# A change to a kernel

A Trainium2 kernel in Tile for eight cores. Each change is traced through the code before it is run; then its result is given, and at the end why.

## The inputs

From the reference program:

~~~python
kernel_name = 'mk_rec_standalone_d1_rec_r8_745814'
_drawn_inputs = setup_float32
def setup_float32(seed: int=0):
    np.random.seed(seed)
    _w = jnp.asarray
    def _rec_inputs():
        import jax
        import jax.numpy as jnp
        _rk = jax.random.key(0)
        r_x0 = -0.000292821 + 1.00034 * jax.random.normal(jax.random.fold_in(_rk, 1), (512, 32, 64), jnp.float32)
        return r_x0
    r_x0 = _rec_inputs()
    def _L0_rec_setup():
        import jax, jax.numpy as jnp
        import numpy as np
        B, M, D = (256, 32, 64)
        SIZES = (128, 128, 128)
        def _cin(x0, Ws, bs):
            h = x0
            outs = []
            n = len(Ws)
            for i in range(n):
                H = h.shape[1]
                Wk = Ws[i].reshape(Ws[i].shape[0], H, M)
                xk = jax.nn.relu(jnp.einsum('bhd,bmd,ohm->bod', h, x0, Wk) + bs[i][None, :, None])
                if i != n - 1:
                    half = xk.shape[1] // 2
                    outs.append(xk[:, :half])
                    h = xk[:, half:]
                else:
                    outs.append(xk)
            return jnp.concatenate([o.sum(axis=-1) for o in outs], axis=1)
        key = jax.random.key(0)
        ks = jax.random.split(key, 7)
        x0 = jax.random.normal(ks[0], (B, M, D), dtype=jnp.float32)
        inp = {'x0': x0}
        prev = M
        for i, s in enumerate(SIZES):
            inp[f'W{i + 1}'] = jax.random.normal(ks[1 + 2 * i], (s, prev * M), dtype=jnp.float32) * 0.05
            inp[f'b{i + 1}'] = jnp.zeros((s,), dtype=jnp.float32)
            prev = s // 2 if i != len(SIZES) - 1 else s
        return inp
    _L0_rec_all = _L0_rec_setup()
    _L0_rec_in = {k: v for k, v in _L0_rec_all.items() if k in ('W1', 'b1', 'W2', 'b2', 'W3', 'b3')}
    del _L0_rec_all
    return {'r_x0': r_x0, 'L0_rec_W1': _L0_rec_in['W1'], 'L0_rec_b1': _L0_rec_in['b1'], 'L0_rec_W2': _L0_rec_in['W2'], 'L0_rec_b2': _L0_rec_in['b2'], 'L0_rec_W3': _L0_rec_in['W3'], 'L0_rec_b3': _L0_rec_in['b3']}
def setup_float32(seed=0):
    import zlib
    import numpy as np
    out = dict(_drawn_inputs(seed))
    spreads = {'L0_rec_b1': (0.0, 0.34), 'L0_rec_b2': (0.0, 0.398), 'L0_rec_b3': (0.0, 0.358)}
    factors = {}
    for name, (base, spread) in spreads.items():
        noise = np.random.default_rng([zlib.crc32(name.encode()), seed]).standard_normal(out[name].shape)
        drawn = base * np.exp(spread * noise) if base else spread * noise
        out[name] = jnp.asarray(drawn.astype(out[name].dtype))
    for name, factor in factors.items():
        out[name] = (out[name] * factor).astype(out[name].dtype)
    return out
def setup_inputs():
    return {k: jnp.asarray(v).astype(jnp.bfloat16) for k, v in setup_float32(0).items()}
~~~

## The kernel

This version passes the check below.

~~~python
import concourse.bass as bass
from concourse import mybir
from concourse.masks import make_identity
BF = mybir.dt.bfloat16
F32 = mybir.dt.float32
ALU = mybir.AluOpType
ACT = mybir.ActivationFunctionType
AX = mybir.AxisListType
NCH = 8
CW = 512
def input_shard_spec():
    cores = ("core_a", "core_b", "hbm")
    return {"r_x0": (cores, None, None), "L0_rec_W2": (cores, None), "L0_rec_W3": (cores, None)}
def view(t, off, dims):
    base = t[:]
    return bass.AP(base.tensor, base.offset + off, [list(base.ap[0])] + [list(d) for d in dims])
def kernel(tc, ins, outs):
    nc = tc.nc
    with (
        tc.sbuf_pool(name="const", bufs=1) as cp,
        tc.sbuf_pool(name="bp", bufs=4) as bp,
        tc.sbuf_pool(name="b1p", bufs=3) as b1p,
        tc.sbuf_pool(name="zp", bufs=9) as zp,
        tc.sbuf_pool(name="zgp", bufs=10) as zgp,
        tc.sbuf_pool(name="ap", bufs=3) as ap_,
        tc.psum_pool(name="psb", bufs=8) as psb,
        tc.tile_pool(name="dram", bufs=1, space=bass.MemoryType.DRAM) as dp,
        tc.manual_schedule(),
        nc.allow_low_precision(reason="bf16 operands; sums are fp32 inside, stored at output precision"),
    ):
        body(tc, nc, ins, outs, cp, bp, b1p, zp, zgp, ap_, psb, dp)
def body(tc, nc, ins, outs, cp, bp, b1p, zp, zgp, ap_, psb, dp):
    x, out = ins["r_x0"], outs[0]
    W1, W2, W3 = ins["L0_rec_W1"], ins["L0_rec_W2"], ins["L0_rec_W3"]
    xt = x[:, :, :].rearrange("b m d -> m b d")
    xm = dp.tile([48, 4096], BF, name="xm")
    b01 = [cp.tile([128, 4, CW], BF, name=f"b01_{c}") for c in range(2)]
    xr01 = cp.tile([32, 2, CW], BF, name="xr01")
    xr0 = cp.tile([128, 2, CW], BF, name="xr0")
    xr1 = cp.tile([128, 2, CW], BF, name="xr1")
    zr01 = cp.tile([128, 2, CW], BF, name="zr01")
    zr = cp.tile([128, 2, CW], BF, name="zr")
    w1 = cp.tile([128, 32, 32], BF, name="w1")
    wq = [cp.tile([64, 1024], BF, name=f"wq{i}") for i in range(2)]
    wmine = [cp.tile([128, 256], BF, name=f"wmine{i}") for i in range(2)]
    wall = [cp.tile([128, 8, 256], BF, name=f"wall{i}") for i in range(2)]
    every = [cp.tile([48, 8, 256], BF, name="every0"), cp.tile([16, 8, 256], BF, name="every1")]
    fins = [cp.tile([48, 256], BF, name="fin0"), cp.tile([16, 256], BF, name="fin1")]
    braw = cp.tile([128, 3], BF, name="braw")
    bias = cp.tile([128, 3], F32, name="bias")
    ident = cp.tile([128, 128], BF, name="ident")
    id2 = cp.tile([128, 64], BF, name="id2")
    E = cp.tile([128, 4, 128], BF, name="E")
    S = cp.tile([128, 4, 128], BF, name="S")
    xs = cp.tile([128, 2, CW], BF, name="xs")
    warm = cp.tile([128, CW], BF, name="warm")
    wx = cp.tile([128, 49, 48], BF, name="wx")
    V = cp.tile([128, 20, 32], BF, name="V")
    w1T = cp.tile([128, 5, 128], BF, name="w1T")
    w3c = cp.tile([128, 16, 128], BF, name="w3c")
    acc12 = cp.tile([128, 64], BF, name="acc12")
    acc3 = cp.tile([128, 64], BF, name="acc3")
    xmf = xm[:, :]
    def bd(v, d=64):
        return v.rearrange("m (b d) -> m b d", d=64)
    def xrows(row, dims, lo, n):
        return bass.AP(xmf.tensor, xmf.offset + row * 4096 + lo, [list(d) for d in dims] + [[1, n]])
    A2 = [None] * NCH
    A3 = [None] * NCH
    S12 = [None] * NCH
    B = [None] * NCH
    B1 = [None] * NCH
    P1 = [None] * NCH
    P2 = [None] * NCH
    Z1 = [None] * NCH
    Z2 = [None] * NCH
    Z3 = [None] * NCH
    def stage_x(lo, hi):
        b = slice(lo // 64, hi // 64)
        nc.sync.dma_start(out=bd(xm[0:32, lo:hi]), in_=xt[:, b])
        nc.sync.dma_start(out=bd(xm[32:48, lo:hi]), in_=xt[0:16, b])
    def load_l1(c, last=nc.sync):
        lo = c * CW
        b1 = b1p.tile([128, 4, CW], BF, name="b1")
        for t, (row, step) in enumerate(((0, 0), (1, 4), (1, 0), (3, 4))):
            (nc.sync if t < 3 else last).dma_start(
                out=b1[:, t], in_=xrows(row, [[step * 4096, 4], [4096, 32]], lo, CW)
            )
        B1[c] = b1
    def load_b(c, k=0, n=16):
        lo = c * CW
        if B[c] is None:
            B[c] = bp.tile([128, 16, CW], BF, name="b")
        step = min(n, 8)
        for k0 in range(k, k + n, step):
            for j in range(2):
                nc.sync.dma_start(
                    out=B[c][64 * j : 64 * j + 64, k0 : k0 + step],
                    in_=xrows(16 * j + k0, [[0, 64], [4096, step]], lo, CW),
                )
    sel = {}
    def sel_mm(c, ks):
        for k in ks:
            p = psb.tile([128, CW], F32, name="pb")
            nc.tensor.matmul(p[:], E[:, k], xs[:, c], start=True, stop=True)
            sel[c, k] = p
    def sel_cp(c, ks):
        for k in ks:
            nc.scalar.copy(out=B[c][:, k], in_=sel.pop((c, k))[:])
    def sel_b(c, ks):
        for k in ks:
            sel_mm(c, (k,))
            sel_cp(c, (k,))
    def rem_mm(c, g, zz):
        P1[c] = psb.tile([128, CW], F32, name="pb")
        rs = slice(32 * g, 32 * g + 32)
        nc.tensor.matmul(P1[c][:], w1T[rs, 4], zz, start=True, stop=False, tile_position=(32 * g, 0))
    def rem01(c, eng):
        eng.tensor_tensor(
            out=zr01[0:32, c], in0=xs[0:32, c], in1=xr01[:, c], op=ALU.mult
        )
    def load_xr(q, c, n):
        for xr, row in ((xr0, 0), (xr1, 16)):
            nc.sync.dma_start(out=xr[0 : 32 * n, q], in_=xrows(row, [[CW, n], [4096, 32]], c * CW, CW))
    def rem(q, n):
        nc.vector.tensor_tensor(
            out=zr[0 : 32 * n, q], in0=xr0[0 : 32 * n, q], in1=xr1[0 : 32 * n, q], op=ALU.mult
        )
    def rem_mms(q, c, n):
        for g in range(n):
            rem_mm(c + g, g, zr[32 * g : 32 * g + 32, q])
    def z1(c):
        z, b1 = zp.tile([128, 4, CW], BF, name="z"), B1[c]
        nc.vector.tensor_tensor(out=z[:, 0:3], in0=b1[:, 0:3], in1=b1[:, 1:4], op=ALU.mult)
        nc.vector.tensor_tensor(out=z[:, 3], in0=b1[:, 3], in1=b1[:, 0], op=ALU.mult)
        Z1[c] = z
    def l1(c, late=None):
        l1_mm(c, late)
        l1_act(c)
    def l1_mm(c, late=None):
        if late is not None:
            P1[c] = psb.tile([128, CW], F32, name="pb")
        p = P1[c]
        for i, t in enumerate(range(4)):
            nc.tensor.matmul(p[:], w1T[:, t], Z1[c][:, t], start=late is not None and i == 0, stop=late is None and i == 3)
        if late is not None:
            nc.tensor.matmul(p[:], w1T[:, 4], late, start=False, stop=True)
    def l1_act(c):
        p = P1[c]
        a2 = ap_.tile([128, CW], BF, name="a2")
        nc.scalar.activation(a2[0:64], p[64:128], ACT.Relu, bias=bias[64:128, 0:1])
        nc.scalar.activation(a2[64:128], p[64:128], ACT.Relu, bias=bias[64:128, 0:1])
        A2[c] = a2
    def s1(c):
        s12 = ap_.tile([128, CW], BF, name="s12")
        nc.scalar.activation(s12[0:64], P1[c][0:64], ACT.Relu, bias=bias[0:64, 0:1])
        S12[c] = s12
    def prod_v(c, a, ks):
        n, k = len(ks), ks[0]
        z = zp.tile([128, 4, CW], BF, name="z")
        nc.vector.tensor_tensor(
            out=z[:, 0:n], in0=a[:].unsqueeze(1).broadcast_to([128, n, CW]), in1=B[c][:, k : k + n], op=ALU.mult
        )
        return [(k + i, z[:, i]) for i in range(n)]
    def prod_g(c, a, k):
        zg = zgp.tile([128, CW], BF, name="zg")
        nc.gpsimd.tensor_tensor(out=zg[:], in0=a[:], in1=B[c][:, k], op=ALU.mult)
        return [(k, zg[:])]
    def prods(c, a, npool, low=False, mid={}):
        zs, zd = [], []
        kp = range(0, npool) if low else range(16 - npool, 16)
        lo, hi = (npool, 16) if low else (0, 16 - npool)
        for k in kp:
            zs += prod_g(c, a, k)
        for i, k in enumerate(range(lo, hi, 4)):
            zd += prod_v(c, a, range(k, min(k + 4, hi)))
            if i in mid:
                mid[i]()
        return zd + zs
    def macs(p, w, zz, between):
        for i, (k, z) in enumerate(zz):
            nc.tensor.matmul(p[:], wcols(w, k), z, start=i == 0, stop=i == 15)
            if i in between:
                between[i]()
    def l2(c, between={}, s=True):
        p = psb.tile([128, CW], F32, name="pb")
        P2[c] = p
        macs(p, 0, Z2[c], between)
        a3 = ap_.tile([128, CW], BF, name="a3")
        nc.scalar.activation(a3[0:64], p[64:128], ACT.Relu, bias=bias[64:128, 1:2])
        nc.scalar.activation(a3[64:128], p[64:128], ACT.Relu, bias=bias[64:128, 1:2])
        A3[c] = a3
        if s:
            s2(c)
    def s2(c):
        nc.scalar.activation(S12[c][64:128], P2[c][0:64], ACT.Relu, bias=bias[0:64, 1:2])
    def l3(c, between={}):
        p = psb.tile([128, CW], F32, name="pb")
        macs(p, 1, Z3[c], between)
        r = ap_.tile([128, CW], BF, name="r3")
        for b in range(8):
            nc.scalar.activation(
                r[:, 64 * b : 64 * b + 64], p[:, 64 * b : 64 * b + 64], ACT.Relu,
                bias=bias[:, 2:3], accum_out=acc3[:, 8 * c + b : 8 * c + b + 1],
            )
    def red(c):
        nc.vector.tensor_reduce(
            out=acc12[:, 8 * c : 8 * c + 8], in_=S12[c][:].rearrange("p (b d) -> p b d", d=64), axis=AX.X, op=ALU.add
        )
    def load_w(i, hq):
        W = (W2, W3)[i][:, :]
        nc.sync.dma_start(
            out=wq[i][32 * hq : 32 * hq + 32, 0:1023],
            in_=bass.AP(W.tensor, W.offset + 1024 * hq, [[1, 2], [2048, 16], [1, 1023]]),
        )
    def turn_w(i):
        for j in range(2):
            nc.vector.transpose(
                out=wmine[i][64 * j : 64 * j + 64].rearrange("p (o k s) -> p k s o", o=16, s=2),
                in_=view(wq[i], 16 * j, [[2, 8], [32, 32]]),
            )
    def send_w(cc, i):
        inc = cc.remote_dma_broadcast_einops(
            wall[i][:], wmine[i][:], remote_sem=cc.sems[2 + i], repeat="R p f -> S p R f"
        )
        cc.wait_inc(cc.sems[2 + i], inc, acquire=[wall[i][:]])
    def wcols(w, k):
        return wall[w][:].rearrange("p r f -> p (r f)")[:, k : k + 16 * 127 + 1 : 16]
    nc.sync.dma_start(out=bd(xs[0:32, 0]), in_=xt[:, 0:8])
    load_w(0, 0)
    load_w(0, 1)
    nc.sync.dma_start(out=bd(xs[0:32, 1]), in_=xt[:, 8:16])
    nc.scalar.preload_act_table(ACT.Relu)
    nc.sync.dma_start(out=bd(xm[0:32, 0:1024]), in_=xt[:, 0:16])
    for h in range(2):
        xr = xr01[16 * h : 16 * h + 16].rearrange("m c n -> m (c n)")
        nc.sync.dma_start(out=bd(xr), in_=xt[16 - 16 * h : 32 - 16 * h, 0:16])
    for i, n in enumerate(("L0_rec_b1", "L0_rec_b2", "L0_rec_b3")):
        nc.sync.dma_start(out=braw[:, i : i + 1], in_=ins[n][:].unsqueeze(1))
    nc.vector.memset(warm[:], 0.0)
    nc.vector.memset(xs[32:64], 0.0)
    nc.vector.memset(xs[64:128], 0.0)
    nc.vector.memset(S[:], 0.0)
    nc.gpsimd.memset(ident[:], 0.0)
    make_identity(nc, ident[:], nomemset=True)
    nc.gpsimd.memset(E[:], 0.0)
    nc.gpsimd.dma_start(out=w1[:], in_=W1[:, :])
    pw = psb.tile([128, CW], F32, name="pb")
    for _ in range(6):
        nc.tensor.matmul(pw[:], warm[:, 0:128], warm[:], start=True, stop=True)
    nc.vector.tensor_reduce(
        out=id2[:, 0:32], in_=ident[:].rearrange("p (r c) -> p c r", r=4), axis=AX.X, op=ALU.add
    )
    nc.vector.tensor_copy(out=id2[:, 32:64], in_=id2[:, 0:32])
    idb = id2[0:32, :]
    for t, (step, g) in enumerate(((1, 0), (2, 4))):
        nc.vector.tensor_copy(
            out=S[0:32, t:4:2].rearrange("p t (g i) -> p t g i", g=4),
            in_=bass.AP(idb.tensor, idb.offset + t, [list(idb.ap[0]), [step, 2], [g, 4], [1, 32]]),
        )
    turn_w(0)
    for c in range(2):
        nc.scalar.copy(out=zr01[32:64, c], in_=warm[32:64, :])
        nc.scalar.copy(out=zr01[64:128, c], in_=warm[64:128, :])
    shared = [every[0][:], every[1][:], wall[0][:], wall[1][:]]
    with tc.collective(replica_groups=[list(range(8))], shared_outs=shared, sems=4) as cc:
        src = ident[0:32, :]
        src = bass.AP(src.tensor, src.offset, [list(src.ap[0]), [1, 4], [16, 2], [0, 64]])
        nc.gpsimd.tensor_copy(out=E[0:32].rearrange("p k (j h) -> p k j h", j=2), in_=src)
        send_w(cc, 0)
        nc.gpsimd.tensor_copy(out=wx[:, 0:32, 32:48], in_=w1[:, :, 0:16])
        load_b(0, 4, 4)
        load_b(0, 8, 4)
        load_b(0, 12, 4)
        load_w(1, 0)
        load_w(1, 1)
        load_b(1, 8, 4)
        load_b(1, 12, 4)
        load_b(1, 4, 4)
        stage_x(1024, 2048)
        load_l1(2)
        load_xr(0, 2, 2)
        load_b(2)
        load_l1(3)
        load_b(3, 0, 8)
        stage_x(2048, 4096)
        load_b(3, 8, 8)
        ps = []
        for c in range(2):
            for t in range(4):
                p = psb.tile([128, CW], F32, name="pb")
                nc.tensor.matmul(p[:], S[:, t], xs[:, c], start=True, stop=True)
                ps.append(p)
        for t in range(4):
            nc.scalar.copy(out=b01[0][:, t], in_=ps[t][:])
        nc.scalar.copy(out=b01[1][:, 0], in_=ps[4][:])
        B1[0], B1[1] = b01
        nc.vector.tensor_copy(out=wx[:, 0:32, 0:32], in_=w1[:])
        nc.vector.tensor_copy(out=wx[:, 32:48, 0:32], in_=w1[:, 0:16, :])
        nc.vector.tensor_copy(out=wx[:, 32:48, 32:33], in_=w1[:, 0:16, 0:1])
        nc.vector.tensor_copy(out=wx[:, 32, 33:48], in_=w1[:, 0, 1:16])
        for t0, step, off, s0 in ((0, 384, 0, 1), (128, 128, 49, 0)):
            nc.vector.tensor_tensor(
                out=view(V, t0, [[step, 2], [32, 4], [1, 32]]),
                in0=view(wx, off + s0, [[2, 2], [4, 4], [49, 32]]),
                in1=view(wx, off + 48 * s0, [[96, 2], [192, 4], [49, 32]]),
                op=ALU.add,
            )
        nc.vector.tensor_copy(out=V[:, 4, :], in_=view(wx, 49, [[49, 32]]))
        nc.vector.tensor_copy(out=V[:, 16:20, :], in_=view(wx, 16, [[0, 4], [49, 32]]))
        z = zp.tile([128, 4, CW], BF, name="z")
        rem01(0, nc.gpsimd)
        rem01(1, nc.gpsimd)
        for t in range(4):
            nc.vector.tensor_tensor(out=z[:, t], in0=b01[0][:, t], in1=b01[0][:, (t + 1) % 4], op=ALU.mult)
        Z1[0] = z
        nc.vector.tensor_copy(out=bias[:], in_=braw[:])
        pt = psb.tile([128, 1024], BF, name="pb")
        for t in range(5):
            nc.tensor.transpose(
                pt[:, 128 * t : 128 * t + 128], V[:, 4 * t : 4 * t + 4, :].rearrange("p s i -> p (s i)"), ident[:]
            )
        nc.scalar.copy(out=w1T[:], in_=pt[:, 0:640].rearrange("p (t o) -> p t o", o=128))
        nc.scalar.copy(out=b01[1][:, 2], in_=ps[6][:])
        nc.vector.tensor_copy(out=b01[1][:, 1], in_=ps[5][:])
        nc.vector.tensor_copy(out=b01[1][:, 3], in_=ps[7][:])
        z1(1)
        sel_b(0, (0, 1))
        l1(0, late=zr01[:, 0])
        sel_b(0, (2, 3))
        sel_mm(1, (0, 1, 2))
        sel_cp(1, (0,))
        l1_mm(1, late=zr01[:, 1])
        l1_act(1)
        sel_cp(1, (1, 2))
        zP = [prod_g(0, A2[0], k) for k in (0, 1, 14, 15)]
        zB = prod_v(0, A2[0], range(4, 8))
        zC = prod_v(0, A2[0], range(8, 12))
        zA = prod_v(0, A2[0], (2, 3))
        zD = prod_v(0, A2[0], (12, 13))
        Z2[0] = zB + zP[0] + zC + zP[1] + zA + zD + zP[2] + zP[3]
        l2(0, {3: lambda: sel_b(1, (3,))}, s=False)
        s1(0)
        turn_w(1)
        zP = prod_g(1, A2[1], 13) + prod_g(1, A2[1], 14)
        send_w(cc, 1)
        zP += prod_g(1, A2[1], 15)
        zA = prod_v(1, A2[1], range(0, 4))
        zC = prod_v(1, A2[1], range(8, 12))
        zD = prod_v(1, A2[1], range(12, 13))
        zQ = sum((prod_g(0, A3[0], k) for k in range(12, 16)), [])
        zB = prod_v(1, A2[1], range(4, 8))
        Z2[1] = zA + zC + zD + zP + zB
        z3A = prod_v(0, A3[0], range(0, 4))
        l2(1, s=False)
        s2(0)
        s1(1)
        s2(1)
        z1(2)
        rem(0, 2)
        z3B = prod_v(0, A3[0], range(4, 8))
        z3C = prod_v(0, A3[0], range(8, 12))
        Z3[0] = z3A + z3B + z3C + zQ
        l3(0, {3: lambda: (rem_mms(0, 2, 2), l1(2))})
        s1(2)
        Z3[1] = prods(1, A3[1], 4)
        Z2[2] = prods(2, A2[2], 4, mid={0: lambda: z1(3)})
        l3(1, {11: lambda: l1(3)})
        l2(2)
        s1(3)
        red(0)
        red(1)
        load_l1(4)
        load_xr(1, 4, 4)
        load_b(4)
        Z2[3] = prods(3, A2[3], 4, low=True)
        z1(4)
        load_l1(5)
        l2(3)
        load_b(5)
        Z3[2] = prods(2, A3[2], 4, mid={0: lambda: rem(1, 4)})
        l3(2, {7: lambda: (rem_mms(1, 4, 4), l1(4))})
        s1(4)
        red(2)
        Z3[3] = prods(3, A3[3], 4)
        z1(5)
        l3(3, {11: lambda: l1(5)})
        s1(5)
        red(3)
        Z2[4] = prods(4, A2[4], 4, low=True)
        load_l1(6)
        l2(4)
        load_b(6)
        Z2[5] = prods(5, A2[5], 4, low=True)
        z1(6)
        load_l1(7)
        def fin_half(i, lo, n, which):
            pf = psb.tile([128, 1024], BF, name="pb")
            nc.tensor.transpose(pf[0:n, 0:128], (acc12, acc3)[which][:, lo : lo + n], ident[:])
            nc.vector.tensor_copy(out=fins[i][:, 128 * which : 128 * which + 128], in_=pf[0:n, 0:128])
        def last_l3(c):
            r = ap_.tile([128, CW], BF, name="r3")
            for lo, n in ((0, 256), (256, 128), (384, 64), (448, 64)):
                p = psb.tile([128, 256], F32, name="pb")
                for i, (k, z) in enumerate(Z3[c]):
                    nc.tensor.matmul(p[:, 0:n], w3c[:, k], z[:, lo : lo + n], start=i == 0, stop=i == 15)
                col = 8 * c + lo // 64
                if lo != 384:
                    for b in range(n // 64):
                        nc.scalar.activation(
                            r[:, lo + 64 * b : lo + 64 * b + 64], p[:, 64 * b : 64 * b + 64], ACT.Relu,
                            bias=bias[:, 2:3], accum_out=acc3[:, col + b : col + b + 1],
                        )
                else:
                    nc.vector.tensor_scalar(
                        out=r[:, lo : lo + n], in0=p[:, 0:n], scalar1=bias[:, 2:3], scalar2=0.0, op0=ALU.add, op1=ALU.max
                    )
                    nc.vector.tensor_reduce(
                        out=acc3[:, col : col + 1], in_=r[:, lo : lo + n].rearrange("p (b d) -> p b d", d=64),
                        axis=AX.X, op=ALU.add,
                    )
                if lo == 0:
                    fin_half(1, 48, 16, 0)
        def send(cc, i):
            inc = cc.remote_dma_broadcast_einops(
                every[i][:], fins[i][:], remote_sem=cc.sems[i], repeat="R p f -> S p R f"
            )
            cc.wait_inc(cc.sems[i], inc, acquire=[every[i][:]])
        def store(i, lo, n):
            nc.sync.dma_start(out=out[:, :].rearrange("(r p) f -> p r f", r=8)[lo : lo + n], in_=every[i][:])
        def period(p, between=None):
            Z3[p - 1] = prods(p - 1, A3[p - 1], 4)
            l2(p, {7: lambda: l1(p + 1)} if p + 1 < NCH else {})
            if p + 1 < NCH:
                s1(p + 1)
            if p == NCH - 1:
                between()
            if p + 1 < NCH:
                Z2[p + 1] = prods(p + 1, A2[p + 1], 4, low=True)
            if p + 2 < NCH:
                z1(p + 2)
            red(p - 1)
            if p + 2 < NCH:
                load_b(p + 2)
            if p < NCH - 1:
                w3copy(range(8 * (p - 5), 8 * (p - 5) + 4))
            l3(p - 1)
            if p < NCH - 1:
                w3copy(range(8 * (p - 5) + 4, 8 * (p - 5) + 8))
        def w3copy(ks):
            nc.scalar.copy(
                out=w3c[:, ks[0] : ks[0] + len(ks)],
                in_=view(wall[1], ks[0], [[1, len(ks)], [16, 128]]),
            )
        for p in range(5, NCH - 1):
            period(p)
        def early():
            fin_half(0, 0, 48, 0)
            fin_half(0, 0, 48, 1)
            send(cc, 0)
            store(0, 0, 48)
        period(NCH - 1, early)
        Z3[7] = prods(7, A3[7], 3)
        red(7)
        last_l3(7)
        fin_half(1, 48, 16, 1)
        send(cc, 1)
        store(1, 48, 16)
~~~

## The check

Each version is built for the chip and then run in the instruction-level simulator with its race detector on. The run must end, and the outputs must be finite and agree with the reference within bounds. A version can fail by a data race, a semaphore race, a deadlock, NaN or inf, wrong values, a read of memory that it has not written, or a refusal by the build. The simulator fills memory that was never written with NaN and refuses most reads of bytes that still belong to an earlier tile. Tile gives a tile its slot at its first write; tiles of one tag take their slots in the order in which the code first writes them, while other ready work may be reordered; a deadlock over slots is found when the kernel is built. The race detector takes semaphore waits and drains, with what follows from them, as order. Queue order serves between TensorE's matmuls and transposes, except in the row-tile case below; on another engine it does not order a compute instruction's write after an earlier compute instruction's read, whatever the distance. It also counts as data races, when nothing orders them, two engines on one PSUM bank and 32-partition quadrant, reads included; two matmuls from different row tiles of one tiling mode into one bank and quadrant; and two Pool instructions in which different Q7 cores both read or both write the same 16 partitions, the cores being counted from each operand's start partition. A wait on an engine's compute instruction covers its earlier compute instructions. Most reads of SBUF or PSUM bytes last written under another tensor's name are refused, padding included.

## Change 1, to the kernel above

~~~diff
--- before.py
+++ after.py
@@ -235,8 +235,8 @@
     for h in range(2):
         xr = xr01[16 * h : 16 * h + 16].rearrange("m c n -> m (c n)")
         nc.sync.dma_start(out=bd(xr), in_=xt[16 - 16 * h : 32 - 16 * h, 0:16])
-    for i, n in enumerate(("L0_rec_b1", "L0_rec_b2", "L0_rec_b3")):
-        nc.sync.dma_start(out=braw[:, i : i + 1], in_=ins[n][:].unsqueeze(1))
+    nc.sync.dma_start(out=braw[:, 0:1], in_=ins["L0_rec_b1"][:].unsqueeze(1))
+    stage_x(1024, 2048)
     nc.vector.memset(warm[:], 0.0)
     nc.vector.memset(xs[32:64], 0.0)
     nc.vector.memset(xs[64:128], 0.0)
@@ -272,12 +272,13 @@
         load_b(0, 4, 4)
         load_b(0, 8, 4)
         load_b(0, 12, 4)
+        for i, n in enumerate(("L0_rec_b2", "L0_rec_b3")):
+            nc.sync.dma_start(out=braw[:, i + 1 : i + 2], in_=ins[n][:].unsqueeze(1))
         load_w(1, 0)
         load_w(1, 1)
         load_b(1, 8, 4)
         load_b(1, 12, 4)
         load_b(1, 4, 4)
-        stage_x(1024, 2048)
         load_l1(2)
         load_xr(0, 2, 2)
         load_b(2)
@@ -314,7 +315,7 @@
         for t in range(4):
             nc.vector.tensor_tensor(out=z[:, t], in0=b01[0][:, t], in1=b01[0][:, (t + 1) % 4], op=ALU.mult)
         Z1[0] = z
-        nc.vector.tensor_copy(out=bias[:], in_=braw[:])
+        nc.vector.tensor_copy(out=bias[:, 0:1], in_=braw[:, 0:1])
         pt = psb.tile([128, 1024], BF, name="pb")
         for t in range(5):
             nc.tensor.transpose(
@@ -342,6 +343,7 @@
         l2(0, {3: lambda: sel_b(1, (3,))}, s=False)
         s1(0)
         turn_w(1)
+        nc.vector.tensor_copy(out=bias[:, 1:3], in_=braw[:, 1:3])
         zP = prod_g(1, A2[1], 13) + prod_g(1, A2[1], 14)
         send_w(cc, 1)
         zP += prod_g(1, A2[1], 15)
@@ -349,19 +351,19 @@
         zC = prod_v(1, A2[1], range(8, 12))
         zD = prod_v(1, A2[1], range(12, 13))
         zQ = sum((prod_g(0, A3[0], k) for k in range(12, 16)), [])
-        zB = prod_v(1, A2[1], range(4, 8))
-        Z2[1] = zA + zC + zD + zP + zB
+        zB = prod_v(1, A2[1], (4, 5)) + prod_v(1, A2[1], (6, 7))
+        Z2[1] = zA + zC + zD + zP[0:2] + zB + zP[2:3]
         z3A = prod_v(0, A3[0], range(0, 4))
         l2(1, s=False)
         s2(0)
         s1(1)
         s2(1)
+        z3B = prod_v(0, A3[0], range(4, 8))
+        z3C = prod_v(0, A3[0], range(8, 12))
         z1(2)
         rem(0, 2)
-        z3B = prod_v(0, A3[0], range(4, 8))
-        z3C = prod_v(0, A3[0], range(8, 12))
         Z3[0] = z3A + z3B + z3C + zQ
-        l3(0, {3: lambda: (rem_mms(0, 2, 2), l1(2))})
+        l3(0, {11: lambda: (rem_mms(0, 2, 2), l1(2))})
         s1(2)
         Z3[1] = prods(1, A3[1], 4)
         Z2[2] = prods(2, A2[2], 4, mid={0: lambda: z1(3)})
~~~

### Trace

1. The diff, in order.
   - Preamble: the loop of three `braw` loads becomes one load of `braw[:, 0:1]`, and `stage_x(1024, 2048)` moves here. It writes DRAM `xm` columns 1024..2047.
   - Collective block: loads of `braw[:, 1:2]` and `braw[:, 2:3]` are added after `load_b(0, 12, 4)`. The old `stage_x` line goes.
   - `bias[:] <- braw[:]` becomes `bias[:, 0:1] <- braw[:, 0:1]`.
   - A new `bias[:, 1:3] <- braw[:, 1:3]` stands after `turn_w(1)`.
   - `zB` of chunk 1 becomes two tiles of tag `z`, and `Z2[1]` is reordered.
   - `z3B`, `z3C` come before `z1(2)`, `rem(0, 2)`.
   - The callback in `l3(0)` moves from index 3 to 11. It touches tag `pb` and `P1[2]`, `P1[3]`.

2. `stage_x(1024, 2048)`. It makes two DMAs: `xm[0:32, 1024:2048]` from `xt[:, 16:32]`, and `xm[32:48, 1024:2048]` from `xt[0:16, 16:32]`. Does any reader come earlier? `load_b(0, ...)` reads from `lo = 0` and `load_b(1, ...)` from `lo = 512`, each 512 wide, so both end by column 1023. The first readers of 1024 and up are `load_l1(2)` and `load_xr(0, 2, 2)`, still after the write. The preamble's `xm[0:32, 0:1024]` write is disjoint. Tile's access tracking supplies the waits, so this move closes.

3. `braw`. Column 0 is loaded before `bias[:, 0:1]` is copied. Columns 1 and 2 are loaded inside the collective block, well before `bias[:, 1:3]` is copied, so every `braw` read follows its writer. `ins[n][:].unsqueeze(1)` is [128, 1], matching `braw[:, i + 1 : i + 2]` for i = 0, 1.

4. `bias` column 0. Its first readers are the activations in `l1_act(0)`, with `bias[64:128, 0:1]`. The copy of column 0 is emitted before the transposes of `V`, and `l1(0, ...)` comes after those. `s1(0)` reads `bias[0:64, 0:1]`, also later. This column is covered.

5. `bias` columns 1 and 2. Is each written before its first read? The order in the new code is:
   - `Z2[0] = zB + ...`
   - `l2(0, {3: ...}, s=False)`
   - `s1(0)`
   - `turn_w(1)`
   - `nc.vector.tensor_copy(out=bias[:, 1:3], in_=braw[:, 1:3])`

   `l2` is an ordinary function that emits at its call. With c = 0 it runs `macs(p, 0, Z2[0], between)`, 16 matmuls, then `nc.scalar.activation(a3[0:64], p[64:128], ACT.Relu, bias=bias[64:128, 1:2])` and the same for `a3[64:128]`. These do not depend on `s`, which guards only `s2(c)`. So two ScalarE instructions read `bias[64:128, 1:2]` before the only write to that column.

6. Could another line have written column 1 of `bias` earlier? `bias` comes from `cp.tile([128, 3], F32, name="bias")` in a pool with `bufs=1`, under its own name. Its only writers are the two `tensor_copy` lines. No memset covers it. The earlier write `bias[:, 0:1]` gives the tile its slot, so the tile as a whole is live, but bytes 4..11 of each partition hold nothing written.

7. Could scheduling put the copy before the read? Dependencies follow program order: the activation is an earlier reader and the copy a later writer of those bytes. Tile records that as write-after-read, and the copy waits for the activations of `l2(0)`. The body also runs under `tc.manual_schedule()`. The reordering is therefore held the wrong way: every legal schedule reads column 1 first.

8. What the read yields. The simulator fills memory never written with NaN, so the operand is NaN on partitions 64..127. The ACTIVATE computes `func(scale * in + bias)`, and the Trainium skill states that ScalarE gives a per-function constant for a NaN argument; for Relu it does not say which. A NaN result would pass through `A3[0]` into `z3A` and `Z3[0]`. The read of unwritten bytes precedes any such result.

9. Does the delayed copy also make a cycle? It waits for ScalarE's `l2(0)` activations, which wait for PE. Those matmuls need the products of chunk 0 and `wall[0]`, all emitted earlier. Vector work behind the copy is not needed by `l2(0)`. The inserted callback `sel_b(1, (3,))` needs only `E`, `xs` and a bank. No cycle appears.

10. `Z2[1]`. `zA` has 4, `zC` 4, `zD` 1, `zP[0:2]` 2, `zB` 2 + 2, `zP[2:3]` 1: 16 entries, so `i == 15` still sets `stop`. The indices are 0-3, 8-11, 12, 13, 14, 4-7 and 15, each once. `prod_v` with `(4, 5)` takes n = 2, k = 4, and `(6, 7)` takes n = 2, k = 6.

11. Tag `z`, 9 slots, in first-write order: Z1[0] is 1, `z1(1)` 2, chunk 0's four are 3..6, chunk 1's `zA`, `zC`, `zD` are 7..9, the split `zB` is 10 and 11, `z3A` 12, `z3B` 13, `z3C` 14, `z1(2)` 15. Number 10 needs 1, released by `l1(0)`; 11 needs 2, released by `l1_mm(1)`; 12..15 need 3..6, released by `l2(0)`. Chunk 1's `prods` take 16..18 and need 7..9, released by `l2(1)`. All those readers are emitted earlier. Numbers 21 and 22 need 12 and 13, released in `l3(0)`, whose callback needs `z1(2)`, number 15, and `rem(0, 2)`. Both are ahead on the Vector queue, so there is no wait cycle.

12. `l3(0)` with index 11. `rem_mms(0, 2, 2)` opens `P1[2]` and `P1[3]`, each its own `pb` tile, while `p` of `l3(0)` is open. Each tile has its own bank, so no group's start clears another's bits. Earlier `pb` tiles are evacuated by code already emitted, among them `s2(0)`, `s1(1)` and `s2(1)`.

13. Weighing. The moved staging, the list order, the slots and the callback hold. The split of the bias copy leaves `l2(0)` reading `bias[64:128, 1:2]` before `bias[:, 1:3]` is written, on every schedule. The forecast is a failure at that read of never-written memory; NaN, if it is what gets reported, would be its consequence.

Verdict before the run: it reads memory that it has not written, or goes out of bounds (chance of passing: 3 in 100).

### Result

The version read memory that it had not written, or went out of bounds.

~~~text
concourse.bass_interp.WorkerFailure: Worker process crashed during simulation: 1 (exit code 1), 3 (exit code 1), 4 (exit code 1), 5 (exit code 1), 6 (exit code 1), 7 (exit code 1), 8 (exit code 1)
Worker 1 raised RuntimeError: Attempt to read data for sbuf tensor bias_139 (id: 25) accessed memory that's uninitialized
(The other workers' errors are in this exception's `raised`, and on stderr.)
~~~

## Trying a fix

Step 5 found this fault. The message's `bias_139` is the tile `bias`, read uninitialized; worker 1 and id 25 locate no line. The likely reader is `l2(0)`, using `bias[64:128, 1:2]`. Moving the late copy just before that call supplies columns 1 and 2.

~~~diff
--- before.py
+++ after.py
@@ -341,8 +341,8 @@
         zD = prod_v(0, A2[0], (12, 13))
         Z2[0] = zB + zP[0] + zC + zP[1] + zA + zD + zP[2] + zP[3]
+        nc.vector.tensor_copy(out=bias[:, 1:3], in_=braw[:, 1:3])
         l2(0, {3: lambda: sel_b(1, (3,))}, s=False)
         s1(0)
         turn_w(1)
-        nc.vector.tensor_copy(out=bias[:, 1:3], in_=braw[:, 1:3])
         zP = prod_g(1, A2[1], 13) + prod_g(1, A2[1], 14)
         send_w(cc, 1)
~~~

Both `braw` loads and the copy now precede every reader of columns 1 and 2, so the reads find written bytes. The copy adds no tile and waits only for loads already issued. The split `zB` shifts later `z` numbers by one, but each slot among the 9 is released by a reader emitted earlier. A fault hidden by the early stop remains the main risk, and it looks small. Chance of passing: 91 in 100.

The patched version passed the check.

The run confirms that, with the copy ahead of `l2(0)`, the check finds no unwritten read and no fault behind it; the patched version was not run on a chip. The patch cures the fault and keeps the later loads of `braw`. It gives up only the copy's place after `turn_w(1)`, so its two transposes now stand behind the copy on the Vector queue. Any place after the loads and before `l2(0)` would also serve.

## Why change 1 failed

The deciding rule is the check's: a version can fail by a read of memory that it has not written. Tile keeps program order between accesses to the same bytes, so a copy written after the activations cannot supply them. Before the change, `bias[:]` was copied whole ahead of the transposes, and so ahead of `l2(0)`.

A chip could give wrong values too. The Trainium skill's ScalarE page gives ACTIVATE as `func(scale * in + bias)`, so leftover SBUF bytes would act as layer 2's bias in `A3[0]` and could spoil the layer 3 half of chunk 0's output rows; `s2(0)`, which reads the same column, stands after the copy. The size of that error was not measured.

The trace in hindsight. Step 5 decided it, by expanding `l2` and seeing that its two activations read column 1 whatever `s` is; step 6 ruled out another writer and step 7 another order. All three hold.

The result settles what step 13 left open, and agrees with the end of step 8: the refused read is what gets reported, not a NaN. The other moves, in steps 2, 10, 11 and 12, stand in the patched version, which passed, so the check found no fault in them together; this settles nothing about the chip. What Relu gives for a NaN argument stays open, and the finding did not rest on it.

To carry over. When one copy into a tile is split and part of it moved later, list every reader of each column, expanding helper functions at their call, and check that each column's write still stands before its first read.
